# A change to a kernel

A Trainium2 kernel in raw Bass. Each change is traced through the code before it is run; then its result is given, and at the end why.

## The inputs

From the reference program:

~~~python
kernel_name = 'mk_dlrm_tower_d1_rec_r8_1f0086'
~~~

The reference program's inputs, by name, type and shape:

~~~text
r_bottom_output: float32 [2048, 128]
ids: int32 [2048, 26]
tbl_0: float32 [1000, 128]
tbl_1: float32 [1250, 128]
tbl_2: float32 [1250, 128]
tbl_3: float32 [1250, 128]
tbl_4: float32 [1250, 128]
tbl_5: float32 [1250, 128]
tbl_6: float32 [12500, 128]
tbl_7: float32 [1250, 128]
tbl_8: float32 [12500, 128]
tbl_9: float32 [12500, 128]
tbl_10: float32 [125000, 128]
tbl_11: float32 [12500, 128]
tbl_12: float32 [1250, 128]
tbl_13: float32 [1250, 128]
tbl_14: float32 [1250, 128]
tbl_15: float32 [12500, 128]
tbl_16: float32 [1250, 128]
tbl_17: float32 [12500, 128]
tbl_18: float32 [12500, 128]
tbl_19: float32 [1250, 128]
tbl_20: float32 [1000, 128]
tbl_21: float32 [1000, 128]
tbl_22: float32 [12500, 128]
tbl_23: float32 [1250, 128]
tbl_24: float32 [1250, 128]
tbl_25: float32 [1000, 128]
W_top1: float32 [479, 512]
b_top1: float32 [512]
W_top2: float32 [512, 256]
b_top2: float32 [256]
W_top3: float32 [256, 1]
~~~

## The kernel

This version passes the check below.

~~~python
import concourse.bass as bass
from concourse import mybir
from contextlib import ExitStack
BATCH = 2048
D = 128
N_TABLES = 26
N_FEAT = N_TABLES + 1
P = 128
TILES = BATCH // P
PAIR = 2
STEPS = TILES // PAIR
MB = PAIR * P
ROWS_PER_BLOCK = 125
ONE_HOT = {1: 1250, 2: 1250, 3: 1250, 4: 1250, 0: 1000, 20: 1000, 21: 1000, 25: 1000}
OH = list(ONE_HOT)
OH_BLOCKS = [ONE_HOT[f] // ROWS_PER_BLOCK for f in OH]
MAX_BLOCKS = max(OH_BLOCKS)
OH_AT = [sum(OH_BLOCKS[:m]) for m in range(len(OH))]
STAGES = 4
BLOCK_KINDS = sorted(set(OH_BLOCKS))
GATHERED = [f for f in range(N_TABLES) if f not in ONE_HOT]
SLOTS = [-1] + GATHERED + OH
N_ROWS = 1 + len(GATHERED)
GROUP = 4
GROUPS = -(-len(GATHERED) // GROUP)
FPAD = 28
QUAD = 32
HALF = N_FEAT // 2
ROWS_PER_K = 9
KT = N_FEAT // ROWS_PER_K
KP = ROWS_PER_K * HALF
TROW = N_FEAT + HALF
H1, H2 = 512, 256
NT1, NT2 = H1 // P, H2 // P
AHEAD = [("A", m) for m in range(4)]
READ_AFTER = {1: [4], 2: [5], 3: [6], 4: [7]}
RING_T0 = [e for j in range(GROUPS) for e in [("T", 0, j)] + [("A", m) for m in READ_AFTER.get(j, [])]]
EARLY_T1 = GROUPS - 1
RING = (RING_T0 + [("T", 1, j) for j in range(EARLY_T1)] + [("P", 0)]
        + [("T", 1, j) for j in range(EARLY_T1, GROUPS)] + AHEAD[:2] + [("P", 1)] + AHEAD[2:])
ENTRIES = len(RING)
BANKS = 4
BANK = [i % BANKS for i in range(ENTRIES)]
if ENTRIES % BANKS == 1:
    BANK[-1] = 1
PASSES = STEPS + 1
assert ENTRIES == PAIR * GROUPS + PAIR + len(OH)
def group_features(j):
    return range(1 + j * GROUP, min(1 + (j + 1) * GROUP, N_ROWS))
def bank_of(entry):
    return BANK[RING.index(entry)]
def filled(step, entry, last=False):
    if last and entry == ("P", 1):
        return filled(step, entry) - 2
    if isinstance(step, int) and step == 0 and entry in AHEAD:
        return AHEAD.index(entry) + 1
    body = step - 1 if entry in AHEAD else step
    return len(AHEAD) + ENTRIES * body + RING.index(entry) + 1
def freed(body, entry):
    i = RING.index(entry)
    same = [k for k in range(ENTRIES) if BANK[k] == BANK[i]]
    if i > same[0]:
        before = same[same.index(i) - 1]
    elif isinstance(body, int) and body == 0:
        return max([n + 1 for n, e in enumerate(AHEAD) if bank_of(e) == BANK[i]], default=0)
    else:
        before = same[-1] - ENTRIES
    return len(AHEAD) + ENTRIES * body + before + 1
def dlrm_tower(nc, bottom, ids, oh_ids, tables, oh_tables, row_ids, w1_pairs, w1_bottom, b1, w2, b2, w3, y):
    fp32, fp32r = mybir.dt.float32, mybir.dt.float32r
    ACT = mybir.ActivationFunctionType
    ALU = mybir.AluOpType
    ctx = ExitStack()
    with ctx:
        def sb(name, shape, dt=fp32):
            return ctx.enter_context(nc.sbuf_tensor(name, shape, dt))
        def ps(name, shape):
            return ctx.enter_context(nc.psum_tensor(name, shape, fp32))
        def sem(name):
            return ctx.enter_context(nc.semaphore(name))
        NG = len(GATHERED)
        ids_sb = sb("ids_sb", [P, PAIR, NG], mybir.dt.uint32)
        botT = sb("botT", [D, PAIR, P])
        emb = sb("emb", [P, PAIR, NG, D])
        embT = sb("embT", [D, PAIR, P, FPAD])
        gramT = sb("gramT", [P, PAIR, N_FEAT + 1, TROW])
        pairs = sb("pairs", [P, PAIR, KT * KP])
        pairsT = sb("pairsT", [KP, KT, PAIR, P])
        w1z_sb = sb("w1z_sb", [KP, KT, H1])
        w1b_sb = sb("w1b_sb", [D, H1])
        w2_sb = sb("w2_sb", [P, NT1, H2])
        w3_sb = sb("w3_sb", [P, H2])
        b1_sb = sb("b1_sb", [P, NT1])
        b2_sb = sb("b2_sb", [P, H2])
        h1_sb = sb("h1_sb", [P, NT1, MB])
        h2_sb = sb("h2_sb", [P, PAIR, H2])
        y_cols = sb("y_cols", [P, TILES])
        y_rows = sb("y_rows", [TILES, P])
        ident = sb("ident", [P, P])
        oh_ids_sb = sb("oh_ids_sb", [ROWS_PER_BLOCK, len(OH), MB], mybir.dt.int32)
        row_ids_sb = sb("row_ids_sb", [ROWS_PER_BLOCK, len(BLOCK_KINDS), MAX_BLOCKS])
        staged = [sb(f"staged{i}", [ROWS_PER_BLOCK, MAX_BLOCKS, D]) for i in range(STAGES)]
        table_hi = sb("table_hi", [ROWS_PER_BLOCK, sum(OH_BLOCKS), D], fp32r)
        table_lo = sb("table_lo", [ROWS_PER_BLOCK, sum(OH_BLOCKS), D], fp32r)
        onehot = [sb(f"onehot{i}", [ROWS_PER_BLOCK, MAX_BLOCKS, MB], fp32r) for i in range(2)]
        ring = [ps(f"ring{i}", [P, GROUP, P]) for i in range(BANKS)]
        gram_ps = ps("gram_ps", [P, QUAD, QUAD])
        mlp_ps = [ps(f"mlp_ps{i}", [P, 512]) for i in range(2)]
        s_ids = [sem(f"ids_loaded_{s}") for s in range(PAIR)]
        s_bot = sem("bottom_loaded")
        s_bot_in = sem("bottom_in_embT")
        s_const = sem("row_ids_loaded")
        s_oh_ids = [sem(f"one_hot_ids_loaded_{m}") for m in range(len(OH))]
        s_tab = [sem(f"table_staged_{i}") for i in range(STAGES)]
        s_w = sem("weights_loaded")
        s_id0 = sem("ident_zeroed")
        s_ident = sem("ident_ready")
        s_gz = sem("gram_psum_zeroed")
        s_emb = [[sem(f"gathered_{s}_{j}") for j in range(GROUPS)] for s in range(PAIR)]
        s_hi = sem("table_hi_ready")
        s_lo = sem("table_lo_ready")
        s_oh = sem("onehot_ready")
        s_fill = sem("ring_filled")
        s_free = sem("ring_copied_out")
        s_gram = sem("gram_done")
        s_gT = sem("gram_transposed")
        s_wrap = sem("gram_wrapped")
        s_pack = sem("pairs_packed")
        s_m1 = sem("h1_products")
        s_h1 = sem("h1_ready")
        s_m2 = sem("h2_products")
        s_h2 = sem("h2_biased")
        s_y = sem("y_ready")
        s_yT = sem("y_transposed")
        s_rows = sem("y_rows_ready")
        s_out = sem("y_stored")
        def mlp_bank(n, tiles):
            if tiles == [1]:
                return gram_ps[:, n * QUAD // 2:(n + 1) * QUAD // 2, :].rearrange("p q g -> p (q g)")
            return mlp_ps[n][:, :]
        def columns(tiles):
            return slice(tiles[0] * P, (tiles[-1] + 1) * P)
        def nth(step, m):
            return len(OH) * step + m + 1
        block = ctx.enter_context(nc.Block())
        @block.sync
        def _(sp):
            def load_tile(step, slot):
                t = step * PAIR + slot
                sp.dma_start(ids_sb[:, slot, :], ids[:, bass.ds(t, 1), :].rearrange("p t f -> p (t f)")).then_inc(s_ids[slot], 16)
            def load_bottom(step):
                sp.dma_start(botT[:, :, :].rearrange("d s b -> d (s b)"), bottom[:, bass.ds(step * MB, MB)]).then_inc(s_bot, 16)
            def load_oh_ids(step, m):
                sp.dma_start(oh_ids_sb[:, m, :], oh_ids[bass.ds(step, 1), m, :].to_broadcast([ROWS_PER_BLOCK, MB])).then_inc(s_oh_ids[m], 16)
            def reload_oh_ids(step, m):
                sp.wait_ge(s_oh, nth(step - 1, m))
                load_oh_ids(step, m)
            load_tile(0, 0)
            sp.dma_start(row_ids_sb[:, :, :], row_ids).then_inc(s_const, 16)
            for m, n in enumerate(OH_BLOCKS):
                load_oh_ids(0, m)
                if m >= STAGES:
                    sp.wait_ge(s_hi, m - STAGES + 1)
                    sp.wait_ge(s_lo, m - STAGES + 1)
                sp.dma_start(staged[m % STAGES][:, 0:n, :], oh_tables[m].rearrange("(p n) d -> p n d", n=n)).then_inc(s_tab[m % STAGES], 16)
                if m == 0:
                    load_tile(0, 1)
                    load_bottom(0)
            sp.dma_start(w1z_sb[:, :, :], w1_pairs.rearrange("(k p) n -> p k n", p=KP)).then_inc(s_w, 16)
            sp.dma_start(w1b_sb[:, :], w1_bottom).then_inc(s_w, 16)
            sp.dma_start(w2_sb[:, :, :], w2.rearrange("(k p) n -> p k n", p=P)).then_inc(s_w, 16)
            sp.dma_start(w3_sb[:, :], w3.to_broadcast([P, H2])).then_inc(s_w, 16)
            sp.dma_start(b1_sb[:, :], b1).then_inc(s_w, 16)
            sp.dma_start(b2_sb[:, :], b2.to_broadcast([P, H2])).then_inc(s_w, 16)
            def loads_of(step):
                for m in range(len(AHEAD) + 1, len(OH)):
                    reload_oh_ids(step, m)
                for slot in range(PAIR):
                    sp.wait_ge(s_fill, filled(step - 1, ("T", slot, GROUPS - 1)))
                    load_tile(step, slot)
            def reload_bottom(step):
                sp.wait_ge(s_m1, step * NT1)
                load_bottom(step)
            for m in range(len(AHEAD) + 1):
                reload_oh_ids(1, m)
            with sp.Fori(1, STEPS - 1) as step:
                loads_of(step)
                reload_bottom(step)
                for m in range(len(AHEAD) + 1):
                    reload_oh_ids(step + 1, m)
            loads_of(STEPS - 1)
            reload_bottom(STEPS - 1)
            sp.wait_ge(s_rows, 1)
            sp.dma_start(y.rearrange("(t p) o -> t (p o)", p=P), y_rows[:, :]).then_inc(s_out, 16)
            sp.wait_ge(s_out, 16)
        @block.gpsimd
        def _(pool):
            pool.memset(ident[:, :], 0.0).then_inc(s_id0, 1)
            pool.wait_ge(s_id0, 1)
            pool.affine_select(out=ident[:, :], in_=ident[:, :], compare_op=ALU.not_equal, fill=1.0,
                               base=0, pattern=[[-1, P]], channel_multiplier=1).then_inc(s_ident, 1)
            def gather(step, slot, wait):
                pool.wait_ge(s_ids[slot], 16 * (step + 1))
                for j in range(GROUPS):
                    if wait:
                        pool.wait_ge(s_fill, filled(step - 1, ("T", slot, j)))
                        pool.nop(nofuse=True)
                    for f in group_features(j):
                        pool.indirect_dma_start(
                            out=emb[:, slot, f - 1, :], out_offset=None, in_=tables[f - 1],
                            in_offset=bass.IndirectOffsetOnAxis(ap=ids_sb[:, slot, f - 1:f], axis=0),
                        ).then_inc(s_emb[slot][j], 16)
            for slot in range(PAIR):
                gather(0, slot, False)
            with pool.Fori(1, STEPS) as step:
                for slot in range(PAIR):
                    gather(step, slot, True)
        @block.tensor
        def _(pe):
            def wait_bank(body, entry):
                n = freed(body, entry)
                if not (isinstance(n, int) and n == 0):
                    pe.wait_ge(s_free, n)
            def read_table(step, body, m, first=False):
                entry = ("A", m)
                pe.wait_ge(s_oh, nth(step, m))
                if first:
                    pe.wait_ge(s_lo, m + 1)
                    pe.wait_ge(s_hi, m + 1)
                if body is not None:
                    wait_bank(body, entry)
                out = ring[bank_of(entry)][:, 0:PAIR, :].rearrange("p s b -> p (s b)")
                n = OH_BLOCKS[m]
                for b in range(n):
                    for part in (table_hi, table_lo):
                        last = pe.matmul(out, part[:, OH_AT[m] + b, :], onehot[m % 2][:, b, :],
                                         start=(b == 0 and part is table_hi), stop=(b == n - 1 and part is table_lo))
                last.then_inc(s_fill, 1)
            def transpose_group(step, slot, j, first):
                entry = ("T", slot, j)
                pe.wait_ge(s_emb[slot][j], 16 * len(group_features(j)) * (step + 1))
                wait_bank(step, entry)
                for i, f in enumerate(group_features(j)):
                    last = pe.transpose(ring[bank_of(entry)][:, i, :], emb[:, slot, f - 1, :], ident[:, :])
                last.then_inc(s_fill, 1)
            def gram(step, slot, first):
                pe.wait_ge(s_free, filled(step, RING_T0[-1] if slot == 0 else ("T", 1, GROUPS - 1)))
                if slot == 0:
                    pe.wait_ge(s_bot_in, step + 1)
                if first and slot == 0:
                    pe.wait_ge(s_gz, 1)
                else:
                    pe.wait_ge(s_gT, step * PAIR + slot)
                for q in range(QUAD):
                    for s in range(P // QUAD):
                        e = embT[:, slot, s * QUAD + q, 0:N_FEAT]
                        last = pe.matmul(gram_ps[s * QUAD:s * QUAD + N_FEAT, q, 0:N_FEAT], e, e,
                                         start=True, stop=True)
                last.then_inc(s_gram, 1)
            def transpose_pairs(step, slot):
                entry = ("P", slot)
                pe.wait_ge(s_pack, step * PAIR + slot + 1)
                wait_bank(step, entry)
                for k in range(KT):
                    last = pe.transpose(ring[bank_of(entry)][0:KP, k, :], pairs[:, slot, k * KP:(k + 1) * KP], ident[:, :])
                last.then_inc(s_fill, 1)
            def h1_products(p, n, tiles, pairs_in=None):
                at = slice(tiles[0], tiles[-1] + 1)
                for m in [0, 1] if n == 0 else [n] if n > 1 else []:
                    if m >= 2:
                        pe.wait_ge(s_h1, p * NT1 + m - 1)
                    pe.matmul(mlp_bank(m % 2, tiles)[:, 0:P * len(tiles)], w1b_sb[:, m * P:(m + 1) * P],
                              botT[:, at, :].rearrange("d s b -> d (s b)"), start=True, stop=False)
                if n == 0:
                    pe.wait_ge(s_free, pairs_in)
                for k in range(KT):
                    last = pe.matmul(mlp_bank(n % 2, tiles)[:, 0:P * len(tiles)], w1z_sb[:, k, n * P:(n + 1) * P],
                                     pairsT[:, k, at, :].rearrange("p s b -> p (s b)"), start=False, stop=(k == KT - 1))
                last.then_inc(s_m1, 1)
            def h2_products(p, tile, tiles):
                bank = mlp_bank(tile - tiles[0], tiles)
                for k in range(NT1):
                    if tile == tiles[0] and k == 0:
                        pe.wait_ge(s_h1, (p + 1) * NT1 - 1)
                    if tile == tiles[0] and k == NT1 - 1:
                        pe.wait_ge(s_h1, (p + 1) * NT1)
                    last = pe.matmul(bank[:, 0:H2], h1_sb[:, k, columns([tile])], w2_sb[:, k, :],
                                     start=(k == 0), stop=(k == NT1 - 1))
                last.then_inc(s_m2, 1)
            both = [0, 1]
            def first_tile(step, first, last):
                for entry in RING_T0:
                    if entry[0] == "T":
                        transpose_group(step, 0, entry[2], first)
                    else:
                        read_table(step, step, entry[1], first)
                if not first:
                    h2_products(step - 1, 0, both)
                gram(step, 0, first)
            def step_of(step, first):
                first_tile(step, first, False)
                for j in range(EARLY_T1):
                    transpose_group(step, 1, j, first)
                if not first:
                    h2_products(step - 1, 1, both)
                transpose_pairs(step, 0)
                for j in range(EARLY_T1, GROUPS):
                    transpose_group(step, 1, j, first)
                read_table(step + 1, step, 0)
                gram(step, 1, first)
                read_table(step + 1, step, 1)
                transpose_pairs(step, 1)
                if first:
                    pe.wait_ge(s_w, 16 * 6)
                else:
                    pe.wait_ge(s_h2, step * PAIR)
                h1_products(step, 0, both, filled(step, ("P", 1)))
                h1_products(step, 1, both)
                read_table(step + 1, step, 2)
                h1_products(step, 2, both)
                h1_products(step, 3, both)
                read_table(step + 1, step, 3)
            def last_step(step):
                first_tile(step, False, True)
                for j in range(EARLY_T1):
                    transpose_group(step, 1, j, False)
                h2_products(step - 1, 1, both)
                transpose_pairs(step, 0)
                pe.wait_ge(s_h2, step * PAIR)
                h1_products(step, 0, [0], filled(step, ("P", 0)))
                h1_products(step, 1, [0])
                for j in range(EARLY_T1, GROUPS):
                    transpose_group(step, 1, j, False)
                h1_products(step, 2, [0])
                gram(step, 1, False)
                h1_products(step, 3, [0])
                h2_products(step, 0, [0])
                transpose_pairs(step, 1)
                for n in range(NT1):
                    h1_products(step + 1, n, [1], filled(step, ("P", 1), True))
                h2_products(step + 1, 1, [1])
            pe.wait_ge(s_ident, 1)
            for m in range(len(AHEAD)):
                read_table(0, None, m, True)
            step_of(0, True)
            with pe.Fori(1, STEPS - 1) as step:
                step_of(step, False)
            last_step(STEPS - 1)
            pe.wait_ge(s_y, TILES)
            pe.transpose(mlp_ps[1][0:TILES, 0:P], y_cols[:, :], ident[:, :]).then_inc(s_yT, 1)
        @block.scalar
        def _(act):
            def copy_out(step, entry, last=False):
                act.wait_ge(s_fill, filled(step, entry, last))
                bank = ring[bank_of(entry)]
                if entry[0] == "A":
                    out, src = embT[:, :, :, N_ROWS + entry[1]], bank[:, 0:PAIR, :]
                elif entry[0] == "T":
                    n = len(group_features(entry[2]))
                    at = group_features(entry[2])[0]
                    out, src = embT[:, entry[1], :, at:at + n], bank[:, 0:n, :].rearrange("p f b -> p b f")
                else:
                    out, src = pairsT[:, :, entry[1], :], bank[0:KP, 0:KT, :]
                nc.scalar.copy(out, src).then_inc(s_free, 1)
            def pack_pairs(step, slot):
                t = step * PAIR + slot
                act.wait_ge(s_gT, t + 1)
                nc.scalar.copy(gramT[:, slot, HALF + 1:N_FEAT, N_FEAT:TROW],
                               gramT[:, slot, HALF + 1:N_FEAT, 0:HALF]).then_inc(s_wrap, 1)
                act.wait_ge(s_wrap, t + 1)
                skew = gramT[:, slot, :, :].rearrange("p g f -> p (g f)")[:, 1:1 + N_FEAT * (TROW + 1)]
                nc.scalar.copy(pairs[:, slot, :].rearrange("p (g c) -> p g c", c=HALF),
                               skew.rearrange("p (g c) -> p g c", c=TROW + 1)[:, :, 0:HALF]).then_inc(s_pack, 1)
            def h1_relu(p, n, tiles):
                act.wait_ge(s_m1, p * NT1 + n + 1)
                nc.scalar.activation(h1_sb[:, n, columns(tiles)], mlp_bank(n % 2, tiles)[:, 0:P * len(tiles)], ACT.Relu,
                                     bias=b1_sb[:, n:n + 1]).then_inc(s_h1, 1)
            both = [0, 1]
            def bottom_in(step):
                act.wait_ge(s_bot, 16 * (step + 1))
                nc.scalar.copy(embT[:, :, :, 0], botT[:, :, :]).then_inc(s_bot_in, 1)
            def first_tile(step, first):
                bottom_in(step)
                for entry in RING_T0:
                    copy_out(step, entry)
                for j in range(EARLY_T1):
                    copy_out(step, ("T", 1, j))
                    if j == 1:
                        pack_pairs(step, 0)
            def step_of(step, first):
                first_tile(step, first)
                copy_out(step, ("P", 0))
                for j in range(EARLY_T1, GROUPS):
                    copy_out(step, ("T", 1, j))
                pack_pairs(step, 1)
                copy_out(step + 1, ("A", 0))
                copy_out(step + 1, ("A", 1))
                copy_out(step, ("P", 1))
                if first:
                    act.wait_ge(s_w, 16 * 6)
                h1_relu(step, 0, both)
                h1_relu(step, 1, both)
                copy_out(step + 1, ("A", 2))
                h1_relu(step, 2, both)
                h1_relu(step, 3, both)
                copy_out(step + 1, ("A", 3))
            def last_step(step):
                first_tile(step, False)
                copy_out(step, ("P", 0))
                h1_relu(step, 0, [0])
                h1_relu(step, 1, [0])
                for j in range(EARLY_T1, GROUPS):
                    copy_out(step, ("T", 1, j))
                h1_relu(step, 2, [0])
                h1_relu(step, 3, [0])
                pack_pairs(step, 1)
                copy_out(step, ("P", 1), True)
                for n in range(NT1):
                    h1_relu(step + 1, n, [1])
            for m, n in enumerate(OH_BLOCKS):
                act.wait_ge(s_tab[m % STAGES], 16 * (m // STAGES + 1))
                nc.scalar.copy(table_hi[:, OH_AT[m]:OH_AT[m] + n, :], staged[m % STAGES][:, 0:n, :]).then_inc(s_hi, 1)
                if 1 <= m <= len(AHEAD):
                    copy_out(0, ("A", m - 1))
            step_of(0, True)
            with act.Fori(1, STEPS - 1) as step:
                step_of(step, False)
            last_step(STEPS - 1)
            act.wait_ge(s_yT, 1)
            nc.scalar.copy(y_rows[:, :], mlp_ps[1][0:TILES, 0:P]).then_inc(s_rows, 1)
        @block.vector
        def _(dve):
            def make_onehot(step, m, first=False):
                n = OH_BLOCKS[m]
                dve.wait_ge(s_oh_ids[m], 16 * (step + 1))
                if not (first and m < 2):
                    before = (step, m - 2) if m >= 2 else (step - 1, max(k for k in range(len(OH)) if k % 2 == m % 2))
                    dve.wait_ge(s_fill, filled(before[0], ("A", before[1])))
                rows = row_ids_sb[:, BLOCK_KINDS.index(n), 0:n]
                nc.vector.tensor_tensor(
                    out=onehot[m % 2][:, 0:n, :],
                    in0=oh_ids_sb[:, m, :].unsqueeze(1).to_broadcast([ROWS_PER_BLOCK, n, MB]),
                    in1=rows.unsqueeze(2).to_broadcast([ROWS_PER_BLOCK, n, MB]),
                    op=ALU.is_equal).then_inc(s_oh, 1)
            def transpose_gram(step, slot):
                t = step * PAIR + slot
                dve.wait_ge(s_gram, t + 1)
                nc.vector.transpose(gramT[:, slot, 0:N_FEAT, 0:QUAD],
                                    gram_ps[:, :, 0:N_FEAT].rearrange("p q g -> p g q")).then_inc(s_gT, 1)
            def y_of(step, slot, tiles):
                t = step * PAIR + slot
                dve.wait_ge(s_m2, t + 1)
                nc.vector.tensor_tensor(out=h2_sb[:, slot, :], in0=mlp_bank(slot - tiles[0], tiles)[:, 0:H2],
                                        in1=b2_sb[:, :], op=ALU.add).then_inc(s_h2, 1)
                dve.wait_ge(s_h2, t + 1)
                nc.vector.scalar_tensor_tensor(out=h2_sb[:, slot, :], in0=h2_sb[:, slot, :], scalar=0.0, in1=w3_sb[:, :],
                                               op0=ALU.max, op1=ALU.mult, accum_out=y_cols[:, bass.ds(t, 1)]).then_inc(s_y, 1)
            both = [0, 1]
            def step_of(step, first):
                if not first:
                    for m in range(len(AHEAD) + 1, len(OH)):
                        make_onehot(step, m)
                make_onehot(step + 1, 0)
                if not first:
                    y_of(step - 1, 0, both)
                transpose_gram(step, 0)
                make_onehot(step + 1, 1)
                if not first:
                    y_of(step - 1, 1, both)
                transpose_gram(step, 1)
                for m in range(2, len(AHEAD) + 1):
                    make_onehot(step + 1, m)
            def last_step(step):
                for m in range(len(AHEAD) + 1, len(OH)):
                    make_onehot(step, m)
                y_of(step - 1, 0, both)
                transpose_gram(step, 0)
                y_of(step - 1, 1, both)
                transpose_gram(step, 1)
                y_of(step, 0, [0])
                y_of(step, 1, [1])
            def split_lo(m):
                n = OH_BLOCKS[m]
                dve.wait_ge(s_tab[m % STAGES], 16 * (m // STAGES + 1))
                dve.wait_ge(s_hi, m + 1)
                nc.vector.tensor_tensor(out=table_lo[:, OH_AT[m]:OH_AT[m] + n, :], in0=staged[m % STAGES][:, 0:n, :],
                                        in1=table_hi[:, OH_AT[m]:OH_AT[m] + n, :].bitcast(fp32), op=ALU.subtract).then_inc(s_lo, 1)
            nc.vector.memset(gram_ps[:, :, :], 0.0).then_inc(s_gz, 1)
            dve.wait_ge(s_const, 16)
            for m in range(len(OH)):
                make_onehot(0, m, True)
                split_lo(m)
            step_of(0, True)
            dve.wait_ge(s_w, 16 * 6)
            with dve.Fori(1, STEPS - 1) as step:
                step_of(step, False)
            last_step(STEPS - 1)
def kernel(**inputs):
    import numpy as np
    import concourse.bacc as bacc
    from concourse import mybir as mb
    from concourse.bass_utils import run_bass_kernel_spmd as run
    nc = bacc.Bacc("TRN2", target_bir_lowering=False, num_devices=1)
    arrays = {}
    def dram_in(name, a):
        a = np.ascontiguousarray(a)
        arrays[name] = a
        return nc.dram_tensor(name, a.shape, mb.dt.from_np(a.dtype), kind="ExternalInput").ap()
    n_pairs = N_FEAT * HALF
    pair_row = {pair: i for i, pair in enumerate(zip(*(v.tolist() for v in np.triu_indices(N_FEAT, k=1))))}
    feature = [f + 1 for f in SLOTS]
    order = np.array([pair_row[tuple(sorted((feature[g], feature[(g + 1 + c) % N_FEAT])))]
                      for g in range(N_FEAT) for c in range(HALF)])
    row_ids = np.zeros((ROWS_PER_BLOCK, len(BLOCK_KINDS), MAX_BLOCKS), np.float32)
    for i, n in enumerate(BLOCK_KINDS):
        row_ids[:, i, :n] = np.arange(ROWS_PER_BLOCK * n).reshape(ROWS_PER_BLOCK, n)
    w1 = np.asarray(inputs["W_top1"])
    ids = np.asarray(inputs["ids"])
    args = [
        dram_in("bottom", np.asarray(inputs["r_bottom_output"]).T),
        dram_in("ids", ids[:, GATHERED].view(np.uint32).reshape(TILES, P, len(GATHERED)).transpose(1, 0, 2)),
        dram_in("oh_ids", ids[:, OH].reshape(STEPS, MB, len(OH)).transpose(0, 2, 1)),
        [dram_in(f"tbl_{f}", inputs[f"tbl_{f}"]) for f in GATHERED],
        [dram_in(f"tbl_{f}", inputs[f"tbl_{f}"]) for f in OH],
        dram_in("row_ids", row_ids),
        dram_in("w1_pairs", w1[order]),
        dram_in("w1_bottom", w1[n_pairs:]),
        dram_in("b1", np.asarray(inputs["b_top1"]).reshape(NT1, P).T),
        dram_in("w2", inputs["W_top2"]),
        dram_in("b2", np.asarray(inputs["b_top2"]).reshape(1, H2)),
        dram_in("w3", np.asarray(inputs["W_top3"]).reshape(1, H2)),
    ]
    y = nc.dram_tensor("y", (BATCH, 1), mb.dt.float32, kind="ExternalOutput").ap()
    dlrm_tower(nc, *args, y)
    r = run(nc, [arrays], core_ids=[0])
    return r.results[0]["y"]
~~~

## The check

Each version is built for the chip and then run in the instruction-level simulator with its race detector on. The run must end, and the outputs must be finite and agree with the reference within bounds. A version can fail by a data race, a semaphore race, a deadlock, NaN or inf, wrong values, a read of memory that it has not written, or a refusal by the build. The simulator fills memory that was never written with NaN and refuses most reads of bytes that still belong to an earlier tile. The race detector takes semaphore waits and drains, with what follows from them, as order. Queue order serves between TensorE's matmuls and transposes, except in the row-tile case below; on another engine it does not order a compute instruction's write after an earlier compute instruction's read, whatever the distance. It also counts as data races, when nothing orders them, two engines on one PSUM bank and 32-partition quadrant, reads included; two matmuls from different row tiles of one tiling mode into one bank and quadrant; and two Pool instructions in which different Q7 cores both read or both write the same 16 partitions, the cores being counted from each operand's start partition. A wait on an engine's compute instruction covers its earlier compute instructions. Most reads of SBUF or PSUM bytes last written under another tensor's name are refused, padding included.

## Change 1, to the kernel above

~~~diff
--- before.py
+++ after.py
@@ -17,6 +17,7 @@
 MAX_BLOCKS = max(OH_BLOCKS)
 OH_AT = [sum(OH_BLOCKS[:m]) for m in range(len(OH))]
 STAGES = 4
+POOL_SPLITS = {1: 1, 2: 3, 3: 5, 4: 7}
 BLOCK_KINDS = sorted(set(OH_BLOCKS))
 GATHERED = [f for f in range(N_TABLES) if f not in ONE_HOT]
 SLOTS = [-1] + GATHERED + OH
@@ -119,6 +120,7 @@
         s_emb = [[sem(f"gathered_{s}_{j}") for j in range(GROUPS)] for s in range(PAIR)]
         s_hi = sem("table_hi_ready")
         s_lo = sem("table_lo_ready")
+        s_lo_pool = sem("table_lo_ready_pool")
         s_oh = sem("onehot_ready")
         s_fill = sem("ring_filled")
         s_free = sem("ring_copied_out")
@@ -142,6 +144,18 @@
             return slice(tiles[0] * P, (tiles[-1] + 1) * P)
         def nth(step, m):
             return len(OH) * step + m + 1
+        def wait_lo(eng, m):
+            by_pool = sum(k <= m for k in POOL_SPLITS.values())
+            if m + 1 > by_pool:
+                eng.wait_ge(s_lo, m + 1 - by_pool)
+            if by_pool:
+                eng.wait_ge(s_lo_pool, by_pool)
+        def split_lo(eng, m, done):
+            n = OH_BLOCKS[m]
+            eng.wait_ge(s_tab[m % STAGES], 16 * (m // STAGES + 1))
+            eng.wait_ge(s_hi, m + 1)
+            eng.tensor_tensor(out=table_lo[:, OH_AT[m]:OH_AT[m] + n, :], in0=staged[m % STAGES][:, 0:n, :],
+                              in1=table_hi[:, OH_AT[m]:OH_AT[m] + n, :].bitcast(fp32), op=ALU.subtract).then_inc(done, 1)
         block = ctx.enter_context(nc.Block())
         @block.sync
         def _(sp):
@@ -161,7 +175,7 @@
                 load_oh_ids(0, m)
                 if m >= STAGES:
                     sp.wait_ge(s_hi, m - STAGES + 1)
-                    sp.wait_ge(s_lo, m - STAGES + 1)
+                    wait_lo(sp, m - STAGES)
                 sp.dma_start(staged[m % STAGES][:, 0:n, :], oh_tables[m].rearrange("(p n) d -> p n d", n=n)).then_inc(s_tab[m % STAGES], 16)
                 if m == 0:
                     load_tile(0, 1)
@@ -210,6 +224,8 @@
                             out=emb[:, slot, f - 1, :], out_offset=None, in_=tables[f - 1],
                             in_offset=bass.IndirectOffsetOnAxis(ap=ids_sb[:, slot, f - 1:f], axis=0),
                         ).then_inc(s_emb[slot][j], 16)
+                    if not wait and slot == 0 and j in POOL_SPLITS:
+                        split_lo(pool, POOL_SPLITS[j], s_lo_pool)
             for slot in range(PAIR):
                 gather(0, slot, False)
             with pool.Fori(1, STEPS) as step:
@@ -225,10 +241,14 @@
                 entry = ("A", m)
                 pe.wait_ge(s_oh, nth(step, m))
                 if first:
-                    pe.wait_ge(s_lo, m + 1)
+                    wait_lo(pe, m)
                     pe.wait_ge(s_hi, m + 1)
                 if body is not None:
                     wait_bank(body, entry)
+                else:
+                    before = [k for k in range(m) if bank_of(("A", k)) == bank_of(entry)]
+                    if before:
+                        pe.wait_ge(s_free, before[-1] + 1)
                 out = ring[bank_of(entry)][:, 0:PAIR, :].rearrange("p s b -> p (s b)")
                 n = OH_BLOCKS[m]
                 for b in range(n):
@@ -294,12 +314,15 @@
                         transpose_group(step, 0, entry[2], first)
                     else:
                         read_table(step, step, entry[1], first)
-                if not first:
+                if first:
+                    for j in range(2):
+                        transpose_group(step, 1, j, first)
+                else:
                     h2_products(step - 1, 0, both)
                 gram(step, 0, first)
             def step_of(step, first):
                 first_tile(step, first, False)
-                for j in range(EARLY_T1):
+                for j in range(2 if first else 0, EARLY_T1):
                     transpose_group(step, 1, j, first)
                 if not first:
                     h2_products(step - 1, 1, both)
@@ -420,8 +443,8 @@
             for m, n in enumerate(OH_BLOCKS):
                 act.wait_ge(s_tab[m % STAGES], 16 * (m // STAGES + 1))
                 nc.scalar.copy(table_hi[:, OH_AT[m]:OH_AT[m] + n, :], staged[m % STAGES][:, 0:n, :]).then_inc(s_hi, 1)
-                if 1 <= m <= len(AHEAD):
-                    copy_out(0, ("A", m - 1))
+                if m + 1 >= STAGES and m + 1 - STAGES < len(AHEAD):
+                    copy_out(0, ("A", m + 1 - STAGES))
             step_of(0, True)
             with act.Fori(1, STEPS - 1) as step:
                 step_of(step, False)
@@ -479,17 +502,12 @@
                 transpose_gram(step, 1)
                 y_of(step, 0, [0])
                 y_of(step, 1, [1])
-            def split_lo(m):
-                n = OH_BLOCKS[m]
-                dve.wait_ge(s_tab[m % STAGES], 16 * (m // STAGES + 1))
-                dve.wait_ge(s_hi, m + 1)
-                nc.vector.tensor_tensor(out=table_lo[:, OH_AT[m]:OH_AT[m] + n, :], in0=staged[m % STAGES][:, 0:n, :],
-                                        in1=table_hi[:, OH_AT[m]:OH_AT[m] + n, :].bitcast(fp32), op=ALU.subtract).then_inc(s_lo, 1)
             nc.vector.memset(gram_ps[:, :, :], 0.0).then_inc(s_gz, 1)
             dve.wait_ge(s_const, 16)
             for m in range(len(OH)):
                 make_onehot(0, m, True)
-                split_lo(m)
+                if m not in POOL_SPLITS.values():
+                    split_lo(dve, m, s_lo)
             step_of(0, True)
             dve.wait_ge(s_w, 16 * 6)
             with dve.Fori(1, STEPS - 1) as step:
~~~

### Trace

**Step 1. The diff in order.**
- `POOL_SPLITS = {1: 1, 2: 3, 3: 5, 4: 7}` maps gather group to table index.
- One new semaphore, `s_lo_pool`.
- New helpers `wait_lo` and `split_lo(eng, m, done)`, touching `staged`, `table_hi`, `table_lo`.
- SP: the reuse wait on `staged` becomes `wait_lo(sp, m - STAGES)`.
- Pool: splits of tables 1, 3, 5, 7 between slot 0's gather groups.
- PE `read_table`: `wait_lo(pe, m)`, and in the prologue a wait on `s_free` for bank reuse.
- PE first step: T(1,0) and T(1,1) move ahead of `gram(0, 0)`.
- ACT prologue: the A copies move two tables later.
- DVE: splits only tables 0, 2, 4, 6.

**Step 2. Constants.** There are 18 gathered tables, so GROUPS=5 and EARLY_T1=4. RING is T00, T01, A4, T02, A5, T03, A6, T04, A7, T10, T11, T12, T13, P0, T14, A0, A1, P1, A2, A3: 20 entries with bank i%4. Banks: A0=3, A1=0, A2=2, A3=3, T00=0, T01=1.

**Step 3. Does `wait_lo` count rightly?** `by_pool` is the number of {1,3,5,7} not above m.
- m=0: s_lo≥1.
- m=1: s_lo≥1, pool≥1.
- m=2: s_lo≥2, pool≥1.
- m=3: 2 and 2.
- m=4: 3 and 2.
- m=5: 3 and 3.
- m=6: 4 and 3.
- m=7: 4 and 4.

DVE increments `s_lo` for 0, 2, 4, 6 in order, Pool `s_lo_pool` for 1, 3, 5, 7 in order. Each threshold names the right split, and each semaphore has one incrementing engine, so no wait can be met by a foreign increment.

**Step 4. Is `staged` overwritten early?** SP loads table 5 into `staged[1]` after s_hi≥2 and `wait_lo(sp, 1)`, which includes Pool's split of 1. Table 7 into `staged[3]` needs s_lo_pool≥2, which is split 3. Tables 4 and 6 need s_lo≥1 and s_lo≥2. Pool's own wait `s_tab[1] >= 16` for m=1 cannot be met by load 5, since load 5 is issued only afterwards; for m=5 the wait is 32. A DMA's full increment of 16 means its data landed, as the Trainium skill's DMA page says, and successive loads on one `s_tab` never overlap.

**Step 5. Is the Pool instruction legal and race free?** All operands are SBUF, partitions 0–124, start partition 0, shape [125, n, 128]. The GPSIMD page of the Trainium skill gives elementwise `TENSOR_TENSOR` on Pool, each core on its native 16 partitions. Inputs are fp32 (`staged`, and `table_hi` bitcast), output fp32r as in the DVE form. The skill does not say whether Pool may write fp32r; the output type is the residual doubt. Different splits write disjoint ranges of `table_lo`, and core k touches the same partitions in all. DVE writing table 0 beside Pool writing table 1 touches other bytes. Before the read, `s_hi >= m+1` covers `table_hi` and `s_tab` covers `staged`. Shared port contention costs time only.

**Step 6. Can PE read an unfinished low part?** First uses: A0–A3 in the prologue with `first=True`, A4–A7 through RING_T0 in step 0, also with `first`. Each takes `wait_lo(pe, m)` plus s_hi. Later reads follow these on PE's queue.

**Step 7. Prologue ring banks.** ACT now runs hi0..hi3, copy A0, hi4, A1, hi5, A2, hi6, A3, hi7. The condition `m + 1 - STAGES < 4` gives m=3..6, so all four copies happen, in order, s_free 1..4. The old order let s_hi≥4 imply that A0 was copied out before A3 refilled bank 3. Is that lost? Here s_hi≥4 no longer implies it, but `before` for m=3 is [0], so PE waits s_free≥1. For A0, A1 and A2 the list is empty and their banks are fresh. In step 0: T00 waits s_free≥2 (A1), T01 nothing, A4 waits 3 (A2), T02 waits 4 (A3). The banks are covered explicitly.

**Step 8. Deadlock in the prologue?** Follow the longest chain.
- hi0..hi3 need only unconditional loads. Pool gathers groups 0 and 1, then split 1 (s_hi≥2), group 2, then split 3 (s_hi≥4). Neither needs PE.
- PE A0 needs lo0, oh0; A1 needs split 1; DVE oh2 waits fill≥1, then lo2; PE A2; oh3 waits fill≥2; PE A3 needs oh3, split 3, s_free≥1, which follows hi3.
- SP loads 4–7 need lo0..lo3 only. hi4 sits behind copy A0, hi5 behind A1, hi6 behind A2, hi7 behind A3; all have fills 1–4 available.
- Pool split 5 waits s_hi≥6, meaning hi0..hi5 done, with copies A0 and A1 ahead. Split 7 waits s_hi≥8, behind copy A3, which needs PE A3 and no Pool split beyond 3.

No cycle so far.

**Step 9. Step 0 on PE.** T00 and T01 need groups 0 and 1, issued before split 1. A4 needs oh4 (fill A2=3), lo4 (s_hi≥5) and s_free≥3. T02 needs group 2. A5 waits oh5 (fill≥4), split 5, and s_free≥5, the T00 copy, reached after hi7 and `bottom_in(0)`. hi7 needs load 7, requiring only splits to 3. DVE oh6 waits fill of A4=7, oh7 waits A5=9; PE A6 and A7 wait on those, and A7 on split 7. T03 comes from group 3 before split 5; T04 from group 4 after split 5 and before split 7. Every supplier lies upstream.

**Step 10. The moved transposes.** Fills remain A7=13, T10=14, T11=15, then gram, then T12=16 from `range(2, 4)`. T10 (bank 1) waits for T03's copy, T11 (bank 2) for A6's. Slot 1 gathers follow split 7, which does not need gram. ACT copies T10 and T11, then `pack_pairs(0, 0)` waits s_gT≥1; PE issues gram(0,0) right after T11, which waits s_free≥13 and s_bot_in, both ahead in ACT. No circle. Did a reader rely on fill 14 implying gram 0? ACT's T10 copy writes `embT` slot 1 while gram 0 reads slot 0. Slot 0 is rewritten only after `pack_pairs(0, 1)`, which waits s_gT≥2. Pool's regather of `emb` slot 1 needs only the transposes.

**Step 11. Removed DVE splits.** Onehot overwrites carry their own `s_fill` waits with unchanged values; `oh_ids_sb` reloads wait on `s_oh`. Nothing rested on DVE's odd splits. Middle steps (such as step 3) and the last step keep their code: `range(0, EARLY_T1)` when not first, ring counts unchanged, and `wait_lo` and `POOL_SPLITS` are inactive.

**Step 12. Weighing.** No fault was found. The riskiest new access is the A3 refill of bank 3 with A0's copy now later, closed by `pe.wait_ge(s_free, before[-1] + 1)`; next is SP's reload of `staged[1]`, closed by `wait_lo(sp, m - STAGES)`. The remaining risk is a builder objection to Pool's fp32r output. The forecast is a pass.

Verdict before the run: it passes the check (chance of passing: 88 in 100).

### Result

The version passed the check.

## Why change 1 passed

A near version failed with a data race:

~~~text
PsumBankConflict: PSUM bank conflict (core 0): PE WRITE(ring3) and the earlier Activation READ(ring3) both use PSUM bank 3, partitions 0-31, and nothing orders them: the earlier instruction is Activation instruction #5 and engine PE is only synchronized with Activation instructions through #4.
Prior Instruction I-2216 : ACT TensorCopy wait:S[ring_filled]>=1 out=[dt.float32@embT_set+19:[[7168, 128], [28, 256]]] in=[dt.float32@ring3_set:[[512, 128], [1, 256]]]  update:S[ring_copied_out]++1
[cut]
~~~

From that version to this one:

~~~diff
--- before.py
+++ after.py
@@ -246,4 +246,8 @@
                 if body is not None:
                     wait_bank(body, entry)
+                else:
+                    before = [k for k in range(m) if bank_of(("A", k)) == bank_of(entry)]
+                    if before:
+                        pe.wait_ge(s_free, before[-1] + 1)
                 out = ring[bank_of(entry)][:, 0:PAIR, :].rearrange("p s b -> p (s b)")
                 n = OH_BLOCKS[m]
~~~

The change most easily breaks where PE fills the ring in the prologue. A0 and A3 both use bank 3, and this phase has `body` None, so `wait_bank` is skipped.

Before the change, ACT ran four table copies with the A0 copy-out among them, after hi1. The wait `pe.wait_ge(s_hi, m + 1)` with value 4 for A3 therefore also covered that copy-out. The change moves it behind hi3, so s_hi at 4 covers only ACT's first four instructions.

The near version lacks the `else` branch. Its message names PE's write of ring3 against Activation instruction #5, with PE synchronized only through #4. That read waits `S[ring_filled]>=1` and writes `embT` at +19, which is `N_ROWS + 0`, so it is the A0 copy-out.

In this version `before` is [0] for m=3, so PE waits for s_free of 1, which that copy increments. A1 and A2 use fresh banks 0 and 2.

The message states the deciding rule: two engines on one PSUM bank and quadrant need an order. The Trainium skill's PSUM page agrees. On a chip, A3 could likely also overwrite sums not yet copied (not run).

The trace in hindsight. The forecast was right. Step 7 decided it: it saw that s_hi of 4 no longer implied the A0 copy-out, and closed that with `before` [0] and s_free of 1.

Step 8 has one false word, "SP loads 4–7 need lo0..lo3 only". They also wait `sp.wait_ge(s_hi, m - STAGES + 1)`, values 1 to 4. ACT reaches those before any ring copy-out, so no cycle follows.

The other recounted numbers stand: fills 7, 9, 13, 14, 15 and 16, and the `wait_lo` thresholds. Step 5's open doubt, Pool writing fp32r, is settled for the build and the simulator; a chip was not run. No step rested on left-out lines.

To carry over. When copy-outs are moved later among an engine's other instructions, check which waits on that engine's other semaphores used to cover them, and whether each bank refill, prologue included, now waits on the copy-out itself.
